# A change to a kernel

A Trainium2 kernel in raw Bass. Each change is traced through the code before it is run; then its result is given, and at the end why.

## The inputs

From the reference program:

~~~python
kernel_name = 'mk_hybrid_d1_jaxref_r8_c911b9'
~~~

The reference program's inputs, by name, type and shape:

~~~text
L0_attn_a_x: float32 [4, 512, 256]
L0_attn_a_norm_w: float32 [256]
L0_attn_a_in_proj_w: float32 [512, 256]
L0_attn_a_conv_w: float32 [4, 256, 256]
L0_attn_a_conv_b: float32 [256]
L0_attn_a_x_proj_w: float32 [96, 256]
L0_attn_a_dt_proj_w: float32 [256, 64]
L0_attn_a_dt_proj_b: float32 [256]
L0_attn_a_A_log: float32 [256, 16]
L0_attn_a_D: float32 [256]
L0_attn_a_out_proj_w: float32 [256, 256]
L0_attn_b_W_in: float32 [256, 1312]
L0_attn_b_A_log: float32 [64]
L0_attn_b_dt_bias: float32 [64]
L0_attn_b_B_norm_bias: float32 [1, 64]
L0_attn_b_C_norm_bias: float32 [1, 64]
L0_attn_b_W_out: float32 [512, 256]
L0_ffn_router_w: float32 [256, 8]
L0_ffn_router_b: float32 [8]
L0_ffn_expert_w: float32 [8, 256, 256]
L0_ffn_expert_b: float32 [8, 256]
L0_ffn_proj_w: float32 [256, 256]
L0_ffn_proj_b: float32 [256]
L0_ffn_norm_w: float32 [256]
~~~

## The kernel

This version passes the check below. Parts that the changes do not touch are left out, as marked.

~~~python
from contextlib import ExitStack
import concourse.bass as bass
import numpy as np
# ... lines 4 to 9 stand in the diff
P = 128
NB = 4
T = 512
D = 256
KD = D // P
TB = T // P
NT = NB * TB
LN_EPS = 1e-5
class Chain:
    def __init__(self, eng, sem, per):
        self.eng, self.sem, self.per, self.base, self.k = eng, sem, per, 0, 0
# ... lines 21 to 27 left out
        assert self.k == self.per, (self.k, self.per)
def bc_last(ap, n):
# ... lines 30 to 36 stand in the diff
    Z = (6, 10)
    with ExitStack() as ctx:
        def sb(name, shape, dt=F32):
            return ctx.enter_context(nc.sbuf_tensor("m_" + name, shape, dt))
        def ps(name, shape):
            return ctx.enter_context(nc.psum_tensor("m_" + name, shape, F32))
        def sem(name):
            return ctx.enter_context(nc.semaphore("m_" + name))
# ... lines 45 to 49 left out
        norm_w = sb("norm_w", [P, KD])
# ... lines 51 to 63 left out
        half = sb("half", [P, TB])
# ... lines 65 to 74 left out
        sp_l = sb("sp_l", [P, KD, T])
        sz = sb("sz", [P, 2, KD, T])
        xs = sb("xs", [P, 2, KD, T])
        delta = sb("delta", [P, 2, KD, T])
        u = sb("u", [P, 2, KD, T])
        bc3 = sb("bc3", [3 * 2 * NS, 2, T], BF16)
# ... lines 81 to 89 stand in the diff
        Bps = ps("Bps", [P, 2, T])
        Cps = ps("Cps", [P, 2, T])
# ... lines 92 to 100 left out
        s_bs = sem("bias_step")
# ... lines 102 to 135 left out
        s_g = sem("g_ready")
# ... lines 137 to 141 left out
        def is_first(b):
            return isinstance(b, int) and b == 0
# ... lines 144 to 146 left out
        def _(sp):
            xv = x_dram.rearrange("b (t p) d -> b p t d", p=P)
            sp.dma_start(x_res[:, 0:TB, :], xv[0]).then_inc(s_x0, 16)
# ... lines 150 to 152 left out
            def rows(dst, src, sem):
                sp.dma_start(dst[:], src.rearrange("(k p) n -> p k n", p=P)).then_inc(sem, 16)
            column(norm_w, w["norm_w"], s_wn)
            rows(w_in, w["in_proj_w"], s_wi)
            sp.dma_start(w_conv[:], w["conv_w"].rearrange("j (k p) n -> p j k n", p=P)).then_inc(s_wc, 16)
            column(conv_b, w["conv_b"], s_wc)
            rows(w_xp, w["x_proj_w"], s_wx)
            sp.dma_start(w_dt[:], w["dt_proj_w"]).then_inc(s_wd, 16)
# ... lines 161 to 171 stand in the diff
            nc.gpsimd.memset(half[:], -0.5).then_inc(s_half, 1)
            nc.gpsimd.memset(eps[:], LN_EPS).then_inc(s_half, 1)
            pool.wait_ge(s_half, 2)
            chain.link(nc.gpsimd.memset(ident[:], 0.0))
            nc.gpsimd.affine_select(out=ident[:], in_=ident[:], compare_op=ALU.not_equal, fill=1.0, base=0,
# ... lines 177 to 179 left out
            def scales(b):
                pool_chain.begin(b)
                pool.wait_ge(s_var, b + 1)
                if not is_first(b):
                    pool.wait_ge(s_h, b)
                pool_chain.link(nc.gpsimd.tensor_tensor(ms[:], var[:], eps[:], ALU.add))
                pool_chain.link(nc.gpsimd.tensor_tensor(rstd[:], ms[:], half[:], ALU.pow))
                pool_chain.link(nc.gpsimd.tensor_tensor(ms[:], var[:], rstd[:], ALU.mult))
                pool_chain.link(nc.gpsimd.tensor_tensor(ms[:], ms[:], rstd[:], ALU.mult))
                pool_chain.link(nc.gpsimd.tensor_tensor(ms[:], ms[:], eps[:], ALU.add))
                pool_chain.link(nc.gpsimd.tensor_tensor(r2[:], ms[:], half[:], ALU.pow))
                nc.gpsimd.tensor_tensor(r2[:], r2[:], rstd[:], ALU.mult).then_inc(s_r2, 1)
                pool_chain.end()
            def residual(b, rows):
                pool.wait_ge(s_xn, b + 1)
                pool.wait_ge(s_h, b + 1)
# ... lines 196 to 201 stand in the diff
                ins = nc.gpsimd.affine_select(out=sel[:], in_=sel[:], compare_op=ALU.not_equal, fill=1.0,
                                              base=-2 * NS * part, pattern=[[-1, 2 * NS], [0, P]],
                                              channel_multiplier=1)
                if part < 2:
# ... lines 206 to 211 stand in the diff
        @block.tensor
        def _(pe):
# ... lines 214 to 266 left out
            pieces = {3: transposes,
# ... lines 268 to 294 left out
            def out_proj(b, fronts):
                pe.wait_ge(s_g, b + 1)
# ... lines 297 to 305 left out
            def sequence(b, ahead):
                for n in range(NS):
# ... lines 308 to 323 left out
                    if ahead and n in pieces:
                        pieces[n](b + 1)
                if not ahead:
                    accumulate(b, NS - 1)
# ... lines 328 to 335 stand in the diff
            broadcast_C(0, 0)
# ... lines 337 to 342 left out
        def _(act):
            def take_hT(b):
                if is_first(b):
                    act.wait_ge(s_wn, 16)
                for k in range(KD):
                    act.wait_ge(s_full, full(b, HT + k))
                    nc.scalar.activation(hT[:, k, :], front[(HT + k) % 2][:], ACT.Copy,
                                         scale=norm_w[:, k:k + 1]).then_inc(s_hT, 1)
            def take_xc(b, k):
                act.wait_ge(s_full, full(b, XC + k))
                nc.scalar.activation(xc[:, k, CT - 1:], front[(XC + k) % 2][:], ACT.Copy).then_inc(s_xc, 1)
            def take_z(b, k):
                act.wait_ge(s_full, full(b, Z[k]))
                nc.scalar.activation(sz[:, b % 2, k, :], front[Z[k] % 2][:], ACT.Silu).then_inc(s_sz, 1)
            def take_conv(b, k):
# ... lines 358 to 360 left out
                nc.scalar.activation(xs[:, b % 2, k, :], front[(CV + k) % 2][:], ACT.Silu,
                                     bias=conv_b[:, k:k + 1]).then_inc(s_xs, 1)
            def take_dlow(b):
                act.wait_ge(s_full, full(b, DBC))
                nc.scalar.activation(dlow[:], front[DBC % 2][0:R, :], ACT.Copy).then_inc(s_dlow, 1)
            def softplus(b):
# ... lines 367 to 369 left out
                nc.scalar.activation(sp_l[:], sp_e[:], ACT.Ln, bias=1.0).then_inc(s_spl, 1)
            pieces = {5: take_hT, 6: lambda b: take_xc(b, 0), 7: lambda b: take_xc(b, 1),
                      9: lambda b: take_conv(b, 0), 11: lambda b: (take_conv(b, 1), take_z(b, 0)),
                      13: take_dlow, 15: softplus}
            def sequence(b, ahead):
                for n in range(NS):
# ... lines 376 to 380 left out
                    for m in range(KD):
                        ins = nc.scalar.activation(dA[:, step % 3, m, :], delta[:, b % 2, m, :], ACT.Exp,
                                                   scale=a_neg[:, m, n:n + 1])
                    ins.then_inc(s_dA, 1)
                    if n == 1:
# ... lines 386 to 393 stand in the diff
            sequence(0, True)
# ... lines 395 to 398 left out
        def _(dve):
# ... lines 400 to 427 left out
            def split_bc(b):
# ... lines 429 to 434 left out
                nc.vector.tensor_tensor(bc3[2 * n:3 * n, b % 2, :], rest[n:2 * n, :], bc3[n:2 * n, b % 2, :],
                                        ALU.subtract).then_inc(s_bc3, 1)
# ... lines 437 to 452 left out
            pieces = {0: statistics, 2: normalise, 12: split_bc, 13: softplus_in}
# ... lines 454 to 460 left out
            def gate(b):
                dve.wait_ge(s_hcu, NS * (b + 1))
                for m in range(KD):
                    ins = nc.vector.scalar_tensor_tensor(y2[:, m, :], xs[:, b % 2, m, :], d_skip[:, m:m + 1],
                                                         yps[:, m, :], ALU.mult, ALU.add)
# ... lines 466 to 472 stand in the diff
                    dve.wait_ge(s_o, KD * b + j + 1)
                    rows = x_res[:, bass.ds(TB * b + 2 * j, 2), :]
                    nc.vector.tensor_tensor(rows, rows, front[1 - j][:].rearrange("p (t d) -> p t d", t=2),
                                            ALU.add).then_inc(s_xo, 1)
            def sequence(b, ahead):
                for n in range(NS):
# ... lines 479 to 500 left out
                    if ahead and n in pieces:
                        pieces[n](b + 1)
                if not ahead:
                    gate(b)
# ... lines 505 to 514 stand in the diff
            dve.wait_ge(s_wa, 32)
            sequence(0, True)
# ... lines 517 to 519 left out
class FfnBiases:
    def __init__(self, nc, ctx, w):
        E = w["router_w"].shape[1]
        self.w, self.E = w, E
        self.PB, self.RB = E * D, E * D + D
        self.n = E * D + D + E
        self.parts = ctx.enter_context(nc.sbuf_tensor("bias_parts", [96, self.n], BF16))
        self.loaded = ctx.enter_context(nc.semaphore("biases_loaded"))
        self.ready = ctx.enter_context(nc.semaphore("bias_parts_cleared"))
        self.whole = None
    def load(self, sp):
        w, PB, RB = self.w, self.PB, self.RB
        sp.dma_start(self.whole[0:1, 0:PB], w["expert_b"].rearrange("e d -> (e d)").unsqueeze(0)).then_inc(self.loaded, 16)
        sp.dma_start(self.whole[0:1, PB:RB], w["proj_b"].unsqueeze(0)).then_inc(self.loaded, 16)
        sp.dma_start(self.whole[0:1, RB:], w["router_b"].unsqueeze(0)).then_inc(self.loaded, 16)
def split_bias(nc, dve, bias, step):
    whole, parts = bias.whole, bias.parts
    dve.wait_ge(bias.loaded, 48)
    dve.wait_ge(bias.ready, 1)
    nc.vector.tensor_copy(parts[0:1], whole[0:1]).then_inc(step, 1)
    dve.wait_ge(step, 1)
    nc.vector.tensor_tensor(whole[32:33], whole[0:1], parts[0:1], ALU.subtract).then_inc(step, 1)
    dve.wait_ge(step, 2)
    nc.vector.tensor_copy(parts[32:33], whole[32:33]).then_inc(step, 1)
    dve.wait_ge(step, 3)
    nc.vector.tensor_tensor(parts[64:65], whole[32:33], parts[32:33], ALU.subtract)
class FfnSignals:
    EB = 2
    def __init__(self, nc, ctx, w):
        E = w["router_w"].shape[1]
        self.experts = [ctx.enter_context(nc.semaphore(f"experts_{j}_loaded")) for j in range(E // self.EB)]
# ... lines 551 to 590 stand in the diff
        eps = sb("eps", [P, TB])
        rms_eps = sb("rms_eps", [P, 1])
# ... lines 593 to 595 left out
        mv = sb("mv", [P, TB, 2])
        ve = sb("ve", [P, TB])
# ... lines 598 to 603 stand in the diff
        rank = sb("rank", [P, 2, E])
        picked = sb("picked", [P, E])
        mid = sb("mid", [P, 2])
        th = sb("th", [P, 2, E])
        wt = sb("wt", [P, E])
        gate = sb("gate", [P, 2, E])
# ... lines 610 to 614 left out
        ss = sb("ss", [P, 2])
# ... lines 616 to 618 left out
        hps = ps("hps", [P, NBANK, EB * D])
        zps = ps("zps", [P, KD, P])
        rps = ps("rps", [P, 2, E])
        cps = ps("cps", [P, KD, P])
        ops = ps("ops", [P, D])
        s_const = sem("constants_ready")
        s_var = sem("var_ready")
        s_rstd = sem("rstd_ready")
        s_pool = sem("pool_step")
# ... lines 628 to 633 stand in the diff
        s_th = sem("tanh_ready")
        s_gate = sem("gate_ready")
        s_h = sem("experts_full")
        s_s = sem("silu_ready")
# ... lines 638 to 647 left out
        def is_first(t):
            return isinstance(t, int) and t == 0
        @block.sync
        def _(sp):
            if load_now:
                weights.load(sp)
        @block.gpsimd
        def _(pool):
            nc.gpsimd.memset(half[:], -0.5).then_inc(s_const, 1)
            nc.gpsimd.memset(eps[:], LN_EPS).then_inc(s_const, 1)
# ... lines 658 to 665 stand in the diff
            def scales(g):
                pool.wait_ge(s_var, g + 1)
                chain.link(nc.gpsimd.tensor_tensor(ve[:], mv[:, :, 1], eps[:], ALU.add))
                nc.gpsimd.tensor_tensor(rstd[:], ve[:], half[:], ALU.pow).then_inc(s_rstd, 1)
            def rms(tile, q):
# ... lines 671 to 673 left out
                nc.gpsimd.tensor_tensor(rr[:, q:q + 1], ms[:, q:q + 1], half[:, 0:1], ALU.pow).then_inc(s_rr, 1)
# ... lines 675 to 690 left out
        def _(pe):
            def turn_z(tile, q):
                pe.wait_ge(s_z, tile + 1)
                if not is_first(tile):
                    pe.wait_ge(s_zT, tile)
# ... lines 696 to 698 left out
            def router(tile, q):
                pe.wait_ge(s_zT, tile + 1)
                if is_first(tile):
                    pe.wait_ge(signals.router, LOADED)
                for k in range(KD):
                    nc.tensor.matmul(rps[:, q, :], zT[:, q, k, :], w_r[:, k, :], start=(k == 0), stop=False)
                nc.tensor.matmul(rps[:, q, :], ones[:], bias3[:, RB:], start=False, stop=True).then_inc(s_r, 1)
            def experts(tile, q, j):
# ... lines 707 to 718 stand in the diff
                for k in range(KD):
                    mm = nc.tensor.transpose(cps[:, k, :], acc[:, q, k * P:(k + 1) * P], ident[:])
                mm.then_inc(s_ct, 1)
            def project(tile, q):
# ... lines 723 to 725 left out
                else:
                    pe.wait_ge(signals.proj, LOADED)
                for k in range(KD):
                    nc.tensor.matmul(ops[:], cT[:, q, k, :], w_p[:, k, :], start=(k == 0), stop=False)
                nc.tensor.matmul(ops[:], ones[:], bias3[:, PB:RB], start=False, stop=True).then_inc(s_o, 1)
            def group(g, last):
                for t in range(TB):
# ... lines 733 to 735 left out
                    for j in range(NBANK):
                        experts(tile, q, j)
                        if j == 1 and not (last and t == TB - 1):
# ... lines 739 to 741 left out
                        if j == 3 and started:
                            project(tile - 1, (t - 1) % 2)
# ... lines 744 to 750 stand in the diff
                group(g, False)
            group(NB - 1, True)
        @block.scalar
# ... lines 754 to 759 stand in the diff
                nc.scalar.activation(th[:, q, :], lg[:, q, :], ACT.Tanh, bias=mid[:, q:q + 1],
                                     scale=-2.0).then_inc(s_th, 1)
            def silu(tile, q, j):
                act.wait_ge(s_h, NBANK * tile + j + 1)
# ... lines 764 to 775 stand in the diff
                    tile, q = TB * g + t, t % 2
                    started = not (is_first(g) and t == 0)
# ... lines 778 to 796 left out
        def _(dve):
# ... lines 798 to 806 left out
            def normalise(tile, t, g):
                if t == 0:
                    dve.wait_ge(s_rstd, g + 1)
# ... lines 810 to 815 stand in the diff
                nc.vector.tensor_tensor(above[:], other, own, ALU.is_lt)
                chain.link(nc.vector.tensor_tensor(equal[:], other, own, ALU.is_equal))
                chain.link(nc.vector.tensor_tensor(equal[:], equal[:], before[:], ALU.mult))
                chain.link(nc.vector.tensor_tensor(above[:], above[:], equal[:], ALU.add))
                chain.link(nc.vector.tensor_reduce(rank[:, q, :], above[:], AX, ALU.add))
                nc.vector.scalar_tensor_tensor(picked[:], rank[:, q, :], 2.0, lg[:, q, :], ALU.is_lt, ALU.mult,
                                               accum_out=mid[:, q:q + 1]).then_inc(s_mid, 1)
            def weigh(tile, q):
                dve.wait_ge(s_th, tile + 1)
# ... lines 825 to 835 stand in the diff
                        ins = nc.vector.tensor_scalar(acc[:, q, :], s[:, q, e, :], gate[:, q, e:e + 1], None,
                                                      ALU.mult)
                    else:
                        ins = nc.vector.scalar_tensor_tensor(acc[:, q, :], s[:, q, e, :], gate[:, q, e:e + 1],
                                                             acc[:, q, :], ALU.mult, ALU.add)
                    if e < E - 1:
                        chain.link(ins)
                ins.then_inc(s_acc, 1)
            def add_input(tile, q, t):
                dve.wait_ge(s_o, tile + 1)
                nc.vector.tensor_tensor(y[:, q, :], ops[:], z[:, t, :], ALU.add).then_inc(s_y, 1)
            def finish(tile, q):
                dve.wait_ge(s_rr, tile + 1)
                if is_first(tile):
                    dve.wait_ge(signals.norm, LOADED)
# ... lines 851 to 853 left out
                nc.vector.tensor_tensor(x_res[:, tile, :], x_res[:, tile, :], o[:, q, :], ALU.add).then_inc(s_x, 1)
            def group(g, last):
                chain.begin(g)
                chain.base = chain.base + 1
                for t in range(TB):
                    tile, q = TB * g + t, t % 2
                    started = not (is_first(g) and t == 0)
                    if not (last and t == TB - 1):
                        normalise(tile + 1, (t + 1) % TB, g + (t + 1) // TB)
                    if t == TB - 2 and not last:
                        statistics(g + 1)
                    route(tile, q)
# ... lines 866 to 872 stand in the diff
                    finish(tile - 1, (t - 1) % 2)
                    add_input(tile, q, t)
                    finish(tile, q)
# ... lines 876 to 885 stand in the diff
        H, DI, NS = w["A_log"].shape[0], w["W_out"].shape[0], w["B_norm_bias"].shape[1]
        self.w_in = ctx.enter_context(nc.sbuf_tensor("s_w_in", [P, KD, w["W_in"].shape[1]], F32))
        self.w_out = ctx.enter_context(nc.sbuf_tensor("s_w_out", [P, DI // P, D], F32))
        self.row = ctx.enter_context(nc.sbuf_tensor("s_row", [P, 2 * H + 2 * NS], F32))
        self.H, self.NS = H, NS
        self.loaded = ctx.enter_context(nc.semaphore("s_weights_loaded"))
        self.n_loads = 5 + KD
    def load(self, sp):
        w, row, H, NS, loaded = self.w, self.row, self.H, self.NS, self.loaded
        for n, name in enumerate(("A_log", "dt_bias")):
            sp.dma_start(row[:, n * H:(n + 1) * H], w[name].partition_broadcast(P)).then_inc(loaded, 16)
        for n, name in enumerate(("B_norm_bias", "C_norm_bias")):
            sp.dma_start(row[:, 2 * H + n * NS:2 * H + (n + 1) * NS],
                         w[name].rearrange("g n -> (g n)").partition_broadcast(P)).then_inc(loaded, 16)
        for k in range(KD):
            sp.dma_start(self.w_in[:, k], w["W_in"][k * P:(k + 1) * P, :]).then_inc(loaded, 16)
        sp.dma_start(self.w_out[:], w["W_out"].rearrange("(g p) n -> p g n", p=P)).then_inc(loaded, 16)
def phase_ssd(nc, x_res, ident, weights):
    w, w_in, w_out, row = weights.w, weights.w_in, weights.w_out, weights.row
    H = w["A_log"].shape[0]
    DI = w["W_out"].shape[0]
    HP = DI // H
    NS = w["B_norm_bias"].shape[1]
# ... lines 909 to 913 left out
    NG = DI // P
    ST = NG
# ... lines 916 to 920 left out
    with ExitStack() as ctx:
        def sb(name, shape, dt=F32):
            return ctx.enter_context(nc.sbuf_tensor("s_" + name, shape, dt))
        def ps(name, shape):
            return ctx.enter_context(nc.psum_tensor("s_" + name, shape, F32))
        def sem(name):
            return ctx.enter_context(nc.semaphore("s_" + name))
# ... lines 928 to 931 left out
        half = sb("half", [P, 2 * TB])
# ... lines 933 to 935 left out
        ones = sb("ones", [P, P])
        tri = sb("tri", [P, P])
        tri_c = sb("tri_c", [P, NC, Q])
        after = sb("after", [P, NC, Q])
# ... lines 940 to 951 left out
        zT = sb("zT", [P, KD, T])
# ... lines 953 to 994 left out
        y2 = sb("y2", [P, NG, P])
# ... lines 996 to 1006 left out
        s_const = sem("constants_ready")
# ... lines 1008 to 1015 left out
        s_zT = sem("zT_ready")
# ... lines 1017 to 1025 left out
        s_g = sem("g_ready")
# ... lines 1027 to 1057 left out
        ZT, RE, XP, CUM, QS, WC, BCT, CBT, HC, EC = 0, 2, 6, 11, 12, 13, 17, 18, 19, 20
        ZP = (10, 14, 15, 16)
# ... lines 1060 to 1066 left out
        def is_first(n):
            return isinstance(n, int) and n == 0
# ... lines 1069 to 1075 left out
        def _(pool):
# ... lines 1077 to 1085 left out
            def scales(b):
                chain.begin(b)
                pool.wait_ge(s_var, b + 1)
                chain.link(nc.gpsimd.tensor_tensor(ve[:], mv[:, :, 1], eps[:], ALU.add))
                nc.gpsimd.tensor_tensor(rstd[:], ve[:], half[:, 0:TB], ALU.pow).then_inc(s_rstd, 1)
# ... lines 1091 to 1158 left out
        def _(pe):
            def claim(b, use):
                last = use - 2 if is_first(b) else use - 1
# ... lines 1162 to 1167 left out
            def turn_zn(b, k):
                pe.wait_ge(s_zn, b + 1)
                bank = claim(b, ZT + k)
# ... lines 1171 to 1173 left out
            def token_proj(b, t, use, cols):
                bank = claim(b, use)
# ... lines 1176 to 1185 left out
            def project_z(b, g):
                bank = claim(b, ZP[g])
# ... lines 1188 to 1207 left out
            def turn_bc(b):
                pe.wait_ge(s_br, b + 1)
                bank = claim(b, BCT)
# ... lines 1211 to 1214 left out
            def c_dot_b(b):
                pe.wait_ge(s_bT, 4 * (b + 1))
                bank = claim(b, CBT)
# ... lines 1218 to 1222 left out
            def running_decay(b):
                bank = claim(b, HC)
# ... lines 1225 to 1234 left out
            pieces = {(2, 0): lambda b: turn_zn(b, 0), (2, 1): lambda b: turn_zn(b, 1),
# ... lines 1236 to 1318 left out
            def sequence(b, ahead):
                for t in range(TB):
                    tile = TB * b + t
                    started = not (is_first(b) and t == 0)
                    for j in range(ST):
                        piece = [pieces.get((ST * t + j, i)) if ahead else None for i in range(2)]
# ... lines 1325 to 1363 left out
        def _(act):
# ... lines 1365 to 1396 left out
            def take_bc(b):
                act.wait_ge(s_f, full(b, BCT))
                bank = front(b, BCT)
# ... lines 1400 to 1411 left out
            pieces = {(2, 0): lambda b: take_zT(b, 0), (2, 1): lambda b: take_zT(b, 1),
# ... lines 1413 to 1435 left out
            def square(tile):
                act.wait_ge(s_y, tile + 1)
                if not is_first(tile):
                    act.wait_ge(s_tail, tile)
                nc.scalar.activation(y2[:], y[:], ACT.Square).then_inc(s_y2, 1)
            def sequence(b, ahead):
                for t in range(TB):
                    tile = TB * b + t
                    started = not (is_first(b) and t == 0)
                    for j in range(ST):
                        piece = [pieces.get((ST * t + j, i)) if ahead else None for i in range(2)]
# ... lines 1447 to 1467 left out
        def _(dve):
# ... lines 1469 to 1522 left out
            def rotate(b):
# ... lines 1524 to 1532 left out
                nc.vector.tensor_tensor(br[:, :, :, NR:], rt[:, 2], rt[:, 3], ALU.add).then_inc(s_br, 1)
# ... lines 1534 to 1574 left out
            def carry_states(b, tile, t, pair):
# ... lines 1576 to 1585 left out
                for c in range(NC):
                    for i in range(2):
# ... lines 1588 to 1592 left out
                        nc.vector.scalar_tensor_tensor(st[:, g, (slot + 1) % (2 * NC), :], st[:, g, slot, :],
                                                       ecs[:, b % 2, g, at:at + 1], sps[:, i, c, :], ALU.mult,
                                                       ALU.add).then_inc(s_rs, 1)
            def combine(b, tile, t):
                dve.wait_ge(s_yo, tile + 1)
                nc.vector.tensor_tensor(y[:], ops[:], ecs[:, b % 2, :, t * P:(t + 1) * P],
                                        ALU.mult).then_inc(s_t1, 1)
                dve.wait_ge(s_t1, tile + 1)
                dve.wait_ge(s_Y, ST * (tile + 1))
                if not is_first(tile):
                    dve.wait_ge(s_tail, tile)
                nc.vector.tensor_tensor(y[:], yps[:, t % 2], y[:], ALU.add).then_inc(s_y, 1)
                dve.wait_ge(s_y, tile + 1)
                dve.wait_ge(s_sz, NG * (b + 1))
                nc.vector.tensor_tensor(gT[:], y[:], szT[:, b % 2, :, t * P:(t + 1) * P], ALU.mult).then_inc(s_gT, 1)
            def mean_square(tile):
                dve.wait_ge(s_tail, tile + 1)
                nc.vector.tensor_scalar(ms[:], mps[:, D:D + 1], 1.0 / DI, RMS_EPS, ALU.mult, ALU.add).then_inc(s_ms, 1)
            def update(tile):
                dve.wait_ge(s_rr, tile + 1)
                nc.vector.scalar_tensor_tensor(x_res[:, tile, :], mps[:, 0:D], rr[:], x_res[:, tile, :], ALU.mult,
                                               ALU.add).then_inc(s_x, 1)
            pieces = {(0, 1): statistics, (1, 0): normalise, (5, 0): raw, (7, 1): rates,
                      (8, 1): lambda b: (angles(b), seen_later(b)), (11, 1): rotate, (12, 1): mask_cb}
            def sequence(b, ahead):
                for t in range(TB):
                    tile = TB * b + t
                    for j in range(ST):
                        piece = [pieces.get((ST * t + j, i)) if ahead else None for i in range(2)]
# ... lines 1622 to 1645 left out
            dve.wait_ge(weights.loaded, 16 * weights.n_loads)
            dve.wait_ge(s_const, NCONST)
            nc.vector.tensor_tensor(strict.rearrange("p c t -> p (c t)"), tri_c[:].rearrange("p c t -> p (c t)"),
                                    ident[:], ALU.subtract).then_inc(s_mask, 1)
            dve.wait_ge(s_mask, 1)
            nc.vector.tensor_reduce(mask_st[:], strict.rearrange("p c t -> p t c"), AX, ALU.add).then_inc(s_mask, 1)
            nc.vector.tensor_reduce(mask_rs[:], after[:].rearrange("p c t -> p t c"), AX, ALU.add).then_inc(s_mask, 1)
# ... lines 1653 to 1656 left out
            for piece in pieces.values():
                if piece not in (statistics, normalise):
                    piece(0)
            prepare(0, 0, 0)
            sequence(0, True)
# ... lines 1662 to 1668 stand in the diff
        a = {n[len("L0_attn_a_"):]: v for n, v in ins.items() if n.startswith("L0_attn_a_")}
        s = {n[len("L0_attn_b_"):]: v for n, v in ins.items() if n.startswith("L0_attn_b_")}
# ... lines 1671 to 1688 stand in the diff
        def _(sp):
            sp.dma_start(out.rearrange("b (t p) d -> p (b t) d", p=P), x_res[:]).then_inc(stored, 16)
            sp.wait_ge(stored, 16)
_TURNED = ("L0_attn_a_in_proj_w", "L0_attn_a_x_proj_w", "L0_attn_a_dt_proj_w", "L0_attn_a_out_proj_w")
def kernel(**inputs):
# ... lines 1694 to 1698 left out
    arrays, aps = {}, {}
    for name, value in inputs.items():
        a = np.asarray(value)
        a = np.ascontiguousarray(a.T if name in _TURNED else a)
# ... lines 1703 to 1708 stand in the diff
~~~

## The check

Each version is built for the chip and then run in the instruction-level simulator with its race detector on. The run must end, and the outputs must be finite and agree with the reference within bounds. A version can fail by a data race, a semaphore race, a deadlock, NaN or inf, wrong values, a read of memory that it has not written, or a refusal by the build. The simulator fills memory that was never written with NaN and refuses most reads of bytes that still belong to an earlier tile. The race detector takes semaphore waits and drains, with what follows from them, as order. Queue order serves between TensorE's matmuls and transposes, except in the row-tile case below; on another engine it does not order a compute instruction's write after an earlier compute instruction's read, whatever the distance. It also counts as data races, when nothing orders them, two engines on one PSUM bank and 32-partition quadrant, reads included; two matmuls from different row tiles of one tiling mode into one bank and quadrant; and two Pool instructions in which different Q7 cores both read or both write the same 16 partitions, the cores being counted from each operand's start partition. A wait on an engine's compute instruction covers its earlier compute instructions. Most reads of SBUF or PSUM bytes last written under another tensor's name are refused, padding included.

## Change 1, to the kernel above

~~~diff
--- before.py
+++ after.py
@@ -4,6 +4,7 @@
 from concourse import mybir
 F32 = mybir.dt.float32
 BF16 = mybir.dt.bfloat16
+F16 = mybir.dt.float16
 ALU = mybir.AluOpType
 ACT = mybir.ActivationFunctionType
 AX = mybir.AxisListType.X
@@ -30,7 +31,7 @@
     return ap.unsqueeze(len(ap.shape)).to_broadcast(list(ap.shape) + [n])
 def bc_mid(ap, n):
     return ap.unsqueeze(1).to_broadcast([ap.shape[0], n] + list(ap.shape[1:]))
-def phase_mamba(nc, x_res, ident, w, x_dram, load_later, bias):
+def phase_mamba(nc, x_res, ident, w, x_dram, load_later, bias, split):
     NS, R = 16, 64
     CT = 4
     HT, XC, CV, DBC, DT, NF = 0, 2, 4, 7, 8, 11
@@ -81,9 +82,10 @@
         dA = sb("dA", [P, 3, KD, T])
         bx = sb("bx", [P, 2, KD, T])
         hs = sb("hs", [P, 2, KD, T])
-        hc = sb("hc", [P, 3, KD, T])
+        place = split.whole[:].rearrange("p j k e n -> p (j k e n)")
+        hc = place[:, 0:3 * KD * T].rearrange("p (i k t) -> p i k t", i=3, k=KD)
         y2 = sb("y2", [P, KD, T])
-        g = sb("g", [P, KD, T])
+        g = place[:, 3 * KD * T:4 * KD * T].rearrange("p (k t) -> p k t", k=KD)
         bias.whole = sb("bias_whole", [33, bias.n])
         front = [ps(f"front{j}", [P, T]) for j in range(2)]
         yps = ps("yps", [P, KD, T])
@@ -161,11 +163,13 @@
             column(dt_b, w["dt_proj_b"], s_wd)
             rows(a_log, w["A_log"], s_wa)
             column(d_skip, w["D"], s_wa)
+            split.load(sp)
+            bias.load(sp)
             for b in range(1, NB):
                 sp.dma_start(x_res[:, b * TB:(b + 1) * TB, :], xv[b]).then_inc(s_x, 16)
             rows(w_out, w["out_proj_w"], s_wo)
-            bias.load(sp)
             load_later(sp)
+            split.keep(sp)
         @block.gpsimd
         def _(pool):
             chain = Chain(pool, s_pool, 4)
@@ -196,6 +200,7 @@
                 nc.gpsimd.tensor_tensor(rows, rows, xn[:], ALU.add).then_inc(s_res, 1)
             scales(0)
             residual(0, x_res[:, 0:TB, :])
+            split.constants()
             nc.gpsimd.memset(bias.parts[:], 0.0).then_inc(bias.ready, 1)
             chain.link(nc.gpsimd.memset(sel[:], 0.0))
             for part in range(3):
@@ -206,6 +211,7 @@
                     chain.link(ins)
             ins.then_inc(s_sel, 1)
             chain.end()
+            split.take_root(pool)
             with pool.Fori(1, NB) as b:
                 scales(b)
                 residual(b, x_res[:, bass.ds(TB * b, TB), :])
@@ -328,8 +334,10 @@
                     out_proj(b, NB)
             pe.wait_ge(s_id, 1)
             pe.wait_ge(s_pad, 1)
-            for piece in pieces.values():
+            for n, piece in pieces.items():
                 piece(0)
+                if n == 7:
+                    split.add_up(pe, Bps[:, 0, :])
             pe.wait_ge(s_sel, 1)
             broadcast_B(0, 0)
             broadcast_B(0, 1)
@@ -386,8 +394,12 @@
                         take_z(b, 1)
                     if ahead and n in pieces:
                         pieces[n](b + 1)
-            for piece in pieces.values():
+            for n, piece in pieces.items():
                 piece(0)
+                if n == 7:
+                    split.square(act)
+                if n == 9:
+                    split.high(act)
             act.wait_ge(s_wa, 32)
             nc.scalar.activation(a_exp[:], a_log[:], ACT.Exp).then_inc(s_ae, 1)
             act.wait_ge(s_a, 1)
@@ -466,7 +478,7 @@
                 ins.then_inc(s_y2, 1)
                 dve.wait_ge(s_y2, b + 1)
                 dve.wait_ge(s_sz, KD * (b + 1))
-                nc.vector.tensor_tensor(g[:], y2[:], sz[:, b % 2], ALU.mult).then_inc(s_g, 1)
+                nc.vector.tensor_tensor(g, y2[:], sz[:, b % 2], ALU.mult).then_inc(s_g, 1)
             def add_output(b):
                 dve.wait_ge(s_res, b + 1)
                 for j in range(KD):
@@ -505,10 +517,16 @@
                     add_output(b)
             statistics(0)
             normalise(0)
-            split_bias(nc, dve, bias, s_bs)
+            split.take_total(dve, Bps[:, 0, :])
+            split.scales(dve)
+            split.low(dve, 0)
+            split.low(dve, 1)
             split_bc(0)
             softplus_in(0)
+            split.low(dve, 2)
+            split.low(dve, 3)
             step_size(0)
+            split_bias(nc, dve, bias, s_bs)
             inject(0, 0)
             dve.wait_ge(s_ae, 1)
             nc.vector.tensor_scalar(a_neg[:], a_exp[:], -1.0, None, ALU.mult).then_inc(s_a, 1)
@@ -551,40 +569,131 @@
         self.router = ctx.enter_context(nc.semaphore("router_loaded"))
         self.proj = ctx.enter_context(nc.semaphore("proj_loaded"))
         self.norm = ctx.enter_context(nc.semaphore("norm_loaded"))
+        self.whole_experts = ctx.enter_context(nc.semaphore("whole_experts_loaded"))
+        self.split = ctx.enter_context(nc.semaphore("experts_split"))
+        self.kept = ctx.enter_context(nc.semaphore("experts_kept"))
+class ExpertScale:
+    NORM, Z_UP = 2.0 ** 14, 2.0 ** 10
+    def __init__(self, nc, ctx):
+        self.back = ctx.enter_context(nc.sbuf_tensor("scale_back", [P, 1], F32))
 class FfnWeights:
-    def __init__(self, nc, ctx, w, signals, turn):
-        E = w["router_w"].shape[1]
-        self.w, self.signals, self.turn = w, signals, turn
-        def sb(name, shape):
-            return ctx.enter_context(nc.sbuf_tensor(f"f{turn}_{name}", shape, F32))
-        self.w_e = sb("w_e", [P, KD, E, D])
+    def __init__(self, nc, ctx, w, signals, kept, turn):
+        E, EB = w["router_w"].shape[1], signals.EB
+        self.w, self.signals, self.kept, self.turn = w, signals, kept, turn
+        def sb(name, shape, dt=F32):
+            return ctx.enter_context(nc.sbuf_tensor(f"f{turn}_{name}", shape, dt))
+        self.parts = sb("parts", [P, E // EB, 2, KD, EB * D], F16)
         self.w_r = sb("w_r", [P, KD, E])
         self.w_p = sb("w_p", [P, KD, D])
         self.norm_w = sb("norm_w", [P, D])
     def load(self, sp):
-        w, signals, EB = self.w, self.signals, self.signals.EB
+        w, signals = self.w, self.signals
         sp.dma_start(self.w_r[:], w["router_w"].rearrange("(k p) e -> p k e", p=P)).then_inc(signals.router, 16)
-        for j, loaded in enumerate(signals.experts):
-            for k in range(KD):
-                sp.dma_start(self.w_e[:, k, EB * j:EB * (j + 1)],
-                             w["expert_w"].rearrange("e (k p) n -> k p e n", p=P)[k, :, EB * j:EB * (j + 1)]
-                             ).then_inc(loaded, 16)
+        if self.turn == 2:
+            for j, loaded in enumerate(signals.experts):
+                sp.dma_start(self.parts[:, j], self.kept[j]).then_inc(loaded, 16)
         sp.dma_start(self.w_p[:], w["proj_w"].rearrange("(k p) n -> p k n", p=P)).then_inc(signals.proj, 16)
         sp.dma_start(self.norm_w[:], w["norm_w"].partition_broadcast(P)).then_inc(signals.norm, 16)
-def phase_ffn(nc, x_res, ident, bias, weights, load_now, tag):
+class ExpertSplit:
+    def __init__(self, nc, ctx, weights, scale, bias):
+        self.nc, self.weights, self.scale, self.bias = nc, weights, scale, bias
+        self.signals, self.NB_ = weights.signals, len(weights.signals.experts)
+        E, EB = bias.E, weights.signals.EB
+        def sb(name, shape):
+            return ctx.enter_context(nc.sbuf_tensor("split_" + name, shape, F32))
+        def sem(name):
+            return ctx.enter_context(nc.semaphore("split_" + name))
+        self.whole = sb("whole", [P, E // EB, KD, EB, D])
+        self.squares = sb("squares", [P, E // EB])
+        self.ones = sb("ones", [P, P])
+        self.total = sb("total", [P, 1])
+        self.root = sb("root", [P, 1])
+        self.half = sb("half", [P, 1])
+        self.up = sb("up", [P, 1])
+        self.up_all = sb("up_all", [P, 1])
+        self.s_const = sem("constants_ready")
+        self.s_sq = sem("squares_ready")
+        self.s_sum = sem("sum_full")
+        self.s_step = sem("vector_step")
+        self.s_root = sem("root_ready")
+        self.s_hi = sem("hi_ready")
+    def load(self, sp):
+        for j in range(self.NB_):
+            for k in range(KD):
+                e = slice(j * self.signals.EB, (j + 1) * self.signals.EB)
+                sp.dma_start(self.whole[:, j, k], self.weights.w["expert_w"].rearrange(
+                    "e (k p) n -> k p e n", p=P)[k, :, e]).then_inc(self.signals.whole_experts, 16)
+    def keep(self, sp):
+        sp.wait_ge(self.signals.split, self.NB_)
+        for j in range(self.NB_):
+            sp.dma_start(self.weights.kept[j], self.weights.parts[:, j]).then_inc(self.signals.kept, 16)
+        sp.wait_ge(self.signals.kept, 16 * self.NB_)
+    def constants(self):
+        self.nc.gpsimd.memset(self.ones[:], 1.0).then_inc(self.s_const, 1)
+        self.nc.gpsimd.memset(self.half[:], -0.5).then_inc(self.s_const, 1)
+    def square(self, act):
+        act.wait_ge(self.signals.whole_experts, 16 * self.NB_ * KD)
+        for j in range(self.NB_):
+            ins = self.nc.scalar.activation(
+                self.weights.parts[:, j, 0].rearrange("p k n -> p (k n)"),
+                self.whole[:, j].rearrange("p k e n -> p (k e n)"), ACT.Square, accum_out=self.squares[:, j:j + 1])
+        ins.then_inc(self.s_sq, 1)
+    def add_up(self, pe, bank):
+        pe.wait_ge(self.s_const, 2)
+        pe.wait_ge(self.s_sq, 1)
+        self.nc.tensor.matmul(bank[:, 0:self.NB_], self.ones[:], self.squares[:], start=True,
+                              stop=True).then_inc(self.s_sum, 1)
+        self.bank = bank
+    def take_total(self, dve, bank):
+        dve.wait_ge(self.s_sum, 1)
+        self.nc.vector.tensor_reduce(self.total[:], bank[:, 0:self.NB_], AX, ALU.add).then_inc(self.s_step, 1)
+        dve.wait_ge(self.s_step, 1)
+        self.nc.vector.tensor_scalar(self.total[:], self.total[:], 1e-30, None, ALU.max).then_inc(self.s_step, 1)
+    def take_root(self, pool):
+        pool.wait_ge(self.s_const, 2)
+        pool.wait_ge(self.s_step, 2)
+        self.nc.gpsimd.tensor_tensor(self.root[:], self.total[:], self.half[:], ALU.pow).then_inc(self.s_root, 1)
+    def scales(self, dve):
+        norm, z_up = self.scale.NORM, self.scale.Z_UP
+        dve.wait_ge(self.s_root, 1)
+        self.nc.vector.scalar_tensor_tensor(self.scale.back[:], self.total[:], 1.0 / (norm * z_up), self.root[:],
+                                            ALU.mult, ALU.mult)
+        self.nc.vector.tensor_scalar(self.up_all[:], self.root[:], norm * z_up, None, ALU.mult)
+        self.nc.vector.tensor_scalar(self.up[:], self.root[:], norm, None, ALU.mult).then_inc(self.s_step, 1)
+        dve.wait_ge(self.s_step, 3)
+        dve.wait_ge(self.bias.loaded, 48)
+        experts = self.bias.whole[0:1, 0:self.bias.PB]
+        self.nc.vector.tensor_scalar(experts, experts, self.up_all[0:1], None, ALU.mult).then_inc(self.s_step, 1)
+        dve.wait_ge(self.s_step, 4)
+    def high(self, act):
+        act.wait_ge(self.s_step, 3)
+        for j in range(self.NB_):
+            self.nc.scalar.activation(self.weights.parts[:, j, 0].rearrange("p k n -> p (k n)"),
+                                      self.whole[:, j].rearrange("p k e n -> p (k e n)"), ACT.Copy,
+                                      scale=self.up[:]).then_inc(self.s_hi, 1)
+    def low(self, dve, j):
+        dve.wait_ge(self.s_hi, j + 1)
+        self.nc.vector.scalar_tensor_tensor(
+            self.weights.parts[:, j, 1].rearrange("p k n -> p (k n)"),
+            self.whole[:, j].rearrange("p k e n -> p (k e n)"), self.up[:],
+            self.weights.parts[:, j, 0].rearrange("p k n -> p (k n)"), ALU.mult,
+            ALU.subtract).then_inc(self.signals.split, 1)
+def phase_ffn(nc, x_res, ident, bias, weights, scale, load_now, tag):
     RMS_EPS = 1e-6
     E, EB = bias.E, weights.signals.EB
     signals, LOADED = weights.signals, 16 * weights.turn
     NBANK = E // EB
+    used = []
     PB, RB, bias3 = bias.PB, bias.RB, bias.parts
-    w_e, w_r, w_p, norm_w = weights.w_e, weights.w_r, weights.w_p, weights.norm_w
+    w_r, w_p, norm_w = weights.w_r, weights.w_p, weights.norm_w
     with ExitStack() as ctx:
         def sb(name, shape, dt=F32):
             return ctx.enter_context(nc.sbuf_tensor(tag + name, shape, dt))
         def ps(name, shape):
             return ctx.enter_context(nc.psum_tensor(tag + name, shape, F32))
         def sem(name):
-            return ctx.enter_context(nc.semaphore(tag + name))
+            used.append(nc.alloc_semaphore(name=tag + name))
+            return used[-1]
         ones = sb("ones", [96, P], BF16)
         before = sb("before", [P, E, E])
         half = sb("half", [P, TB])
@@ -598,6 +707,8 @@
         rstd = sb("rstd", [P, TB])
         z = sb("z", [P, TB, D])
         zT = sb("zT", [P, 2, KD, P])
+        zh = sb("zh", [P, 2, KD, P], F16)
+        zl = sb("zl", [P, 2, KD, P], F16)
         lg = sb("lg", [P, 2, E])
         above = sb("above", [P, E, E])
         equal = sb("equal", [P, E, E])
@@ -628,6 +739,7 @@
         s_z = sem("z_ready")
         s_zt = sem("z_turned")
         s_zT = sem("zT_ready")
+        s_zl = sem("zl_ready")
         s_r = sem("logits_full")
         s_v = sem("vector_step")
         s_mid = sem("mid_ready")
@@ -658,8 +770,10 @@
             nc.gpsimd.memset(rms_eps[:], RMS_EPS).then_inc(s_const, 1)
             nc.gpsimd.memset(per_d[:], 1.0 / D).then_inc(s_const, 1)
             nc.gpsimd.memset(ones[:], 1.0).then_inc(s_const, 1)
+            nc.gpsimd.memset(ss[:], 0.0).then_inc(s_const, 1)
+            nc.gpsimd.memset(mid[:], 0.0).then_inc(s_const, 1)
             nc.gpsimd.memset(before[:], 1.0).then_inc(s_const, 1)
-            pool.wait_ge(s_const, 6)
+            pool.wait_ge(s_const, 8)
             nc.gpsimd.affine_select(out=before[:], in_=before[:], compare_op=ALU.is_gt, fill=0.0, base=0,
                                     pattern=[[1, E], [-1, E]], channel_multiplier=0).then_inc(s_const, 1)
             chain = Chain(pool, s_pool, 1 + 2 * TB)
@@ -707,12 +821,15 @@
                 if not is_first(tile):
                     pe.wait_ge(s_s, NBANK * tile + j - NBANK + 1)
                 else:
-                    pe.wait_ge(signals.experts[j], LOADED * KD)
+                    if load_now:
+                        pe.wait_ge(signals.experts[j], 16)
+                if j == 0:
+                    pe.wait_ge(s_zl, tile + 1)
                 cols = slice(EB * D * j, EB * D * (j + 1))
                 for k in range(KD):
-                    nc.tensor.matmul(hps[:, j, :], zT[:, q, k, :],
-                                     w_e[:, k, EB * j:EB * (j + 1), :].rearrange("p e n -> p (e n)"),
-                                     start=(k == 0), stop=False)
+                    for z_part, w_part in ((zh, 0), (zh, 1), (zl, 0)):
+                        nc.tensor.matmul(hps[:, j, :], z_part[:, q, k, :], weights.parts[:, j, w_part, k, :],
+                                         start=(k == 0 and z_part is zh and w_part == 0), stop=False)
                 nc.tensor.matmul(hps[:, j, :], ones[:], bias3[:, cols], start=False, stop=True).then_inc(s_h, 1)
             def turn_combined(tile, q):
                 pe.wait_ge(s_acc, tile + 1)
@@ -744,7 +861,7 @@
                 if last:
                     turn_combined(tile, q)
                     project(tile, q)
-            pe.wait_ge(s_const, 7)
+            pe.wait_ge(s_const, 9)
             turn_z(0, 0)
             group(0, False)
             with pe.Fori(1, NB - 1) as g:
@@ -754,6 +871,7 @@
         def _(act):
             def take_zT(tile, q):
                 act.wait_ge(s_zt, tile + 1)
+                nc.scalar.activation(zh[:, q], zps[:], ACT.Copy, scale=scale.Z_UP)
                 nc.scalar.activation(zT[:, q], zps[:], ACT.Copy).then_inc(s_zT, 1)
             def tanh(tile, q):
                 act.wait_ge(s_mid, tile + 1)
@@ -764,12 +882,14 @@
                 if not (isinstance(tile, int) and tile < 2):
                     act.wait_ge(s_acc, tile - 1)
                 nc.scalar.activation(s[:, q, EB * j:EB * (j + 1), :].rearrange("p e n -> p (e n)"),
-                                     hps[:, j, :], ACT.Silu).then_inc(s_s, 1)
+                                     hps[:, j, :], ACT.Silu, scale=scale.back[:]).then_inc(s_s, 1)
             def take_cT(tile, q):
                 act.wait_ge(s_ct, tile + 1)
                 nc.scalar.activation(cT[:, q], cps[:], ACT.Copy).then_inc(s_cT, 1)
             def square(tile, q):
                 act.wait_ge(s_y, tile + 1)
+                if is_first(tile):
+                    act.wait_ge(s_const, 9)
                 nc.scalar.activation(sq[:], y[:, q, :], ACT.Square, accum_out=ss[:, q:q + 1]).then_inc(s_ss, 1)
             def group(g, last):
                 for t in range(TB):
@@ -810,6 +930,8 @@
                 nc.vector.tensor_scalar(z[:, t, :], x_res[:, tile, :], mv[:, t, 0:1], rstd[:, t:t + 1],
                                         ALU.subtract, ALU.mult).then_inc(s_z, 1)
             def route(tile, q):
+                if is_first(tile):
+                    dve.wait_ge(s_const, 9)
                 dve.wait_ge(s_r, tile + 1)
                 chain.link(nc.vector.tensor_scalar(lg[:, q, :], rps[:, q, :], -0.5, None, ALU.mult))
                 other, own = bc_mid(lg[:, q, :], E), bc_last(lg[:, q, :], E)
@@ -825,11 +947,17 @@
                 chain.link(nc.vector.tensor_scalar(wt[:], th[:, q, :], 0.5, 0.5, ALU.mult, ALU.add))
                 nc.vector.scalar_tensor_tensor(gate[:, q, :], rank[:, q, :], 2.0, wt[:], ALU.is_lt,
                                                ALU.mult).then_inc(s_gate, 1)
-            def combine(tile, q):
+            def rest_of_z(tile, q):
+                dve.wait_ge(s_zT, tile + 1)
+                nc.vector.scalar_tensor_tensor(zl[:, q], zT[:, q], scale.Z_UP, zh[:, q], ALU.mult,
+                                               ALU.subtract).then_inc(s_zl, 1)
+            def combine(tile, q, ahead):
                 if not (isinstance(tile, int) and tile < 2):
                     dve.wait_ge(s_ct, tile - 1)
                 dve.wait_ge(s_gate, tile + 1)
                 for e in range(E):
+                    if e == 2 * EB and ahead:
+                        rest_of_z(tile + 1, 1 - q)
                     if e % EB == 0:
                         dve.wait_ge(s_s, NBANK * tile + e // EB + 1)
                     if e == 0:
@@ -866,7 +994,7 @@
                     if not (is_first(g) and t < 2):
                         finish(tile - 2, q)
                     weigh(tile, q)
-                    combine(tile, q)
+                    combine(tile, q, not (last and t == TB - 1))
                     if started:
                         add_input(tile - 1, (t - 1) % 2, (t - 1) % TB)
                 if last:
@@ -876,10 +1004,12 @@
             chain.begin(0)
             statistics(0)
             normalise(0, 0, 0)
+            rest_of_z(0, 0)
             group(0, False)
             with dve.Fori(1, NB - 1) as g:
                 group(g, False)
             group(NB - 1, True)
+    nc.clear_and_free_semaphores(used)
 class SsdWeights:
     def __init__(self, nc, ctx, w):
         self.w = w
@@ -1662,7 +1792,7 @@
             with dve.Fori(1, NB - 1) as b:
                 sequence(b, True)
             sequence(NB - 1, False)
-def hybrid_block(nc, ins, out):
+def hybrid_block(nc, ins, kept, out):
     with ExitStack() as ctx:
         x_res = ctx.enter_context(nc.sbuf_tensor("x_res", [P, NT, D], F32))
         ident = ctx.enter_context(nc.sbuf_tensor("ident", [P, P], F32))
@@ -1671,18 +1801,21 @@
         f = {n[len("L0_ffn_"):]: v for n, v in ins.items() if n.startswith("L0_ffn_")}
         bias = FfnBiases(nc, ctx, f)
         signals = FfnSignals(nc, ctx, f)
+        scale = ExpertScale(nc, ctx)
         with ExitStack() as before_ffn2:
             ssd = SsdWeights(nc, before_ffn2, s)
             with ExitStack() as before_ssd:
-                ffn1 = FfnWeights(nc, before_ssd, f, signals, 1)
+                ffn1 = FfnWeights(nc, before_ssd, f, signals, kept, 1)
                 def load_later(sp):
                     ffn1.load(sp)
                     ssd.load(sp)
-                phase_mamba(nc, x_res, ident, a, a["x"], load_later, bias)
-                phase_ffn(nc, x_res, ident, bias, ffn1, False, "f1_")
+                with ExitStack() as first:
+                    split = ExpertSplit(nc, first, ffn1, scale, bias)
+                    phase_mamba(nc, x_res, ident, a, a["x"], load_later, bias, split)
+                phase_ffn(nc, x_res, ident, bias, ffn1, scale, False, "f1_")
             phase_ssd(nc, x_res, ident, ssd)
-        ffn2 = FfnWeights(nc, ctx, f, signals, 2)
-        phase_ffn(nc, x_res, ident, bias, ffn2, True, "f2_")
+        ffn2 = FfnWeights(nc, ctx, f, signals, kept, 2)
+        phase_ffn(nc, x_res, ident, bias, ffn2, scale, True, "f2_")
         stored = ctx.enter_context(nc.semaphore("stored"))
         block = ctx.enter_context(nc.Block())
         @block.sync
@@ -1703,6 +1836,8 @@
         arrays["in_" + name] = a
         aps[name] = nc.dram_tensor("in_" + name, a.shape, mb.dt.from_np(a.dtype), kind="ExternalInput").ap()
     out = nc.dram_tensor("out_x", (NB, T, D), F32, kind="ExternalOutput").ap()
-    hybrid_block(nc, aps, out)
+    E = inputs["L0_ffn_expert_w"].shape[0]
+    kept = nc.dram_tensor("kept", (E // FfnSignals.EB, P, 2, KD, FfnSignals.EB * D), F16, kind="Internal").ap()
+    hybrid_block(nc, aps, kept, out)
     r = run_bass_kernel_spmd(nc, [arrays], core_ids=[0])
     return r.results[0]["out_x"]
~~~

### Trace

1. Hunks in order.
- F16 is added, and `phase_mamba` takes `split`.
- `hc` and `g` become views of `split.whole`.
- SP issues `split.load` and `bias.load` early and ends with `split.keep`.
- Pool gains `constants` and `take_root`.
- PE gains `add_up` into `Bps[:, 0, :]`.
- ACT gains `square` and `high`.
- DVE gains `take_total`, `scales` and four `low`, and `split_bias` moves after them.
- `FfnWeights` holds fp16 `parts` in place of `w_e`, and turn 2 reloads them from DRAM `kept`.
- The FFN gains `zh`, `zl`, `s_zl`, two memsets (`ss`, `mid`), the counts 8 and 9, and three fp16 matmuls per k. Silu gains a scale, and the semaphores move to `alloc_semaphore` with one final clear.

2. Shapes. `EB` is 2, and the printed `j == 3` branch gives at least four banks. The listed layout fits E = 8: `whole` is 4·2·2·256 = 4096 fp32 per partition. `hc` takes 3·2·512 = 3072 of them and `g` the remaining 1024, so the views fill it exactly. `parts` is 4·2·2·512 fp16 = 16 KiB, the size of the old `w_e`. `whole` is 16 KiB and replaces `hc` (12 KiB) and `g` (4 KiB). What is left is `split.ones`, 512 B, and a few columns. In the FFN, `zh` and `zl` add 1 KiB each. The growth is small.

3. Can the prologue deadlock? PE `add_up` waits for `s_const` 2 and `s_sq` 1. ACT `square` follows `take_xc(0, 1)` and needs only 8 loads, 16·4·2 = 128, which SP issues without a wait in the printed lines. PE must have filled XC+1 by its entry 7; ACT takes that bank at its own entry 7, so a later PE entry would be odd. Most of the PE dictionary, including key 7, is left out.

4. After `s_sum`, DVE raises `s_step` to 1, then 2. Pool `take_root` waits for 2 and raises `s_root`. Before that Pool needs `s_xn` 1 and `s_h` 1; `s_xn` is named for the normalised input, which precedes `take_total` on DVE, and the line raising `s_h` is not printed. DVE `scales` reaches 3, which releases ACT `high`, and 4 after `bias.loaded` 48, which SP now loads early. ACT `high` comes after `take_conv(0, 0)`, and nothing in the chain up to step 3 waits on `high`. DVE `low(0)` and `low(1)` wait for `s_hi` 1 and 2. No cycle appears.

5. Does the `Bps` bank clash? PE writes it, DVE reads it after `s_sum`, and `broadcast_B(0, 0)` writes it again later. The broadcast needs `bc3`, signalled by `s_bc3` after `take_total` on DVE. Its wait is in left-out lines, but the data dependency demands one.

6. ACT writes `parts[:, j, 0]` twice, in `square` and in `high`. Between them lie `s_sq` 1, `s_sum`, `s_root` and `s_step` 3, and ACT waits on the last. That orders the writes. `low` reads behind `s_hi`.

7. Do later `hc` writes overtake the reads of `whole`? Queue order on DVE does not order a write after an earlier read. `split_bias` now follows `low(3)` and contains `dve.wait_ge(step, 1)`, whose increment comes from a DVE instruction issued after every `low`. That wait covers the four reads on DVE. ACT's reads are covered by `s_hi` 4. PE later reads `hc` and `g` under the same tensor name, written first by DVE. This closes with the moved call.

8. `scales`: `back`, `up_all` and `up` are written, then `wait_ge(s_step, 3)` covers all three before the bias row is scaled. Step 4 is awaited before `split_bias` reads the row. `bias.ready` and `bias.loaded` are still awaited.

9. `keep`: SP waits for `split` 4, so both halves are final, then stores four blocks and waits for `kept` 64. The f2 load reads DRAM after that wait on the same sequencer. `kept[j]` and `parts[:, j]` are both [128, 2, 2, 512]. In f2 `experts[j]` receives 16 and the wait asks 16. In f1 there is no wait, since `parts` was finished in the earlier block and SP awaited `split` there.

10. Values. up = 2^14/‖W‖ keeps each weight at or below 16384. A normalised row of 256 has |z| under 16, so `zh` stays under 16384 too, inside fp16. The sum is scaled by 2^24/‖W‖, and so is the bias row. `back` is total·root/2^24 = ‖W‖/2^24, applied by Silu. The dropped product is `zl` by the low weight, about 2^-22 relative. Only the k = 0, `zh`, part 0 matmul has start set, so the bank's bits are cleared once, as the Trainium skill's PSUM page requires for one group.

11. Ordering of `zh`, `zl`. ACT writes `zh`, then `zT` with the increment; DVE `rest_of_z` waits for `s_zT`, and PE at j = 0 waits for `s_zl` tile+1. Could ACT overwrite `zh[q]` for tile+2 too early? It waits for `s_zt` of tile+2, a PE transpose issued during tile+1 after j = 0 there. PE order covers the experts of tile, and `s_zl` tile+2 covers the DVE reads. For `zl[1-q]`, DVE waits for `s_zT` of tile+1, which follows `turn_z(tile+1)` on PE and hence the experts of tile−1.

12. Does `rest_of_z(tile+1)` at e = 4 stall? It needs `turn_z(tile+1)`, which PE issues around j = 1 of tile, and `normalise(tile+1)`, done earlier on DVE. ACT's `take_zT` position is left out. Only a place behind `square(tile-1)`, which waits for `add_input` after `combine`, would lock it. For tile 0, `rest_of_z(0, 0)` precedes the group and needs only the first transpose. The last tile passes `ahead` False.

13. Constants: five old memsets, two new and `before` give 8; the select gives 9. PE, the first `route` and the first `square` wait for 9, so the memsets precede the accumulator writes. `squares` has no memset, but each column is written by its own accumulator output before PE reads it.

14. Clears: `clear_and_free_semaphores(used)` runs after the ExitStack, hence after the Block has exited. What the builder orders around it is not printed and is not guessed at. Operands are legal: Pool touches SBUF only, fp16 matmuls write fp32 PSUM, and each output is one 2 KiB bank.

15. No printed line yields a fault. The riskiest new access is DVE writing `hc` over `split.whole`, closed by `dve.wait_ge(step, 1)` in the moved `split_bias`. Residual doubt lies in the semaphore clear and in the unseen PE and ACT piece positions. The forecast is that the version passes.

Verdict before the run: it passes the check (chance of passing: 72 in 100).

### Result

The version failed with a semaphore race.

~~~text
SemaphoreRace: Activation (I-7034) increments semaphore 169:s_a_exp_ready from 0 to 1 but is not ordered after Pool (I-4699), which cleared it: on hardware the increment may land before that and be discarded.
~~~

## Trying a fix

Step 14 left the clear open, and it is the fault. `s_a_exp_ready` takes its `s_` prefix from `phase_ssd`. Pool (I-4699) is likely the clear that `nc.clear_and_free_semaphores(used)` issues after `f1_`. It frees number 169, `phase_ssd` takes it, and Activation (I-7034) raises it with no wait behind that clear. A repair needs order between clear and reuse. The `nc.semaphore` context, which the change dropped only in `phase_ffn`, served every phase before. `stored`, allocated after `f2_`, has the same exposure; restoring the context mends both.

~~~diff
--- before.py
+++ after.py
@@ -684,5 +684,4 @@
     signals, LOADED = weights.signals, 16 * weights.turn
     NBANK = E // EB
-    used = []
     PB, RB, bias3 = bias.PB, bias.RB, bias.parts
     w_r, w_p, norm_w = weights.w_r, weights.w_p, weights.norm_w
@@ -693,6 +692,5 @@
             return ctx.enter_context(nc.psum_tensor(tag + name, shape, F32))
         def sem(name):
-            used.append(nc.alloc_semaphore(name=tag + name))
-            return used[-1]
+            return ctx.enter_context(nc.semaphore(tag + name))
         ones = sb("ones", [96, P], BF16)
         before = sb("before", [P, E, E])
@@ -1010,5 +1008,4 @@
                 group(g, False)
             group(NB - 1, True)
-    nc.clear_and_free_semaphores(used)
 class SsdWeights:
     def __init__(self, nc, ctx, w):
~~~

The same context released these semaphores in the version that passed, and `phase_mamba` still uses it ahead of `f1_`, where no race was reported. Both reuses, in `phase_ssd` and by `stored`, return to that form. The number of live semaphores per phase stays the same and no buffer changes. The remaining risk is a second fault that the first hid, in the `f2_` reload, the fp16 ordering or the values. Chance of passing: 85 in 100.

The patched version stopped with an error in the simulator.

~~~text
RuntimeError: Attempt to wait on semaphore #160 f2_ss_ready but uncleared and last updated by m_hc_ready
~~~

### A second try, on top of the first

The first try had the cause right, but its patch fell short: the race is gone only because the clear is gone. The new message says that `f2_ss_ready` waits on semaphore #160, last updated by `m_hc_ready` and never cleared. So leaving an `nc.semaphore` context does not clear the number. The change adds six semaphores in `ExpertSplit`, three in `FfnSignals` and one per `phase_ffn`, so a number of `phase_mamba` likely comes round again in `f2_`. The clear after `f1_` gave `phase_ssd` clean numbers and has to stay. What it lacked was order towards the engines that reuse them. The repair restores allocation and clear and puts an all-engine barrier directly behind the clear, inside `phase_ffn`, so that `phase_ssd` and `stored` are both covered.

~~~diff
--- before.py
+++ after.py
@@ -684,4 +684,5 @@
     signals, LOADED = weights.signals, 16 * weights.turn
     NBANK = E // EB
+    used = []
     PB, RB, bias3 = bias.PB, bias.RB, bias.parts
     w_r, w_p, norm_w = weights.w_r, weights.w_p, weights.norm_w
@@ -692,5 +693,6 @@
             return ctx.enter_context(nc.psum_tensor(tag + name, shape, F32))
         def sem(name):
-            return ctx.enter_context(nc.semaphore(tag + name))
+            used.append(nc.alloc_semaphore(name=tag + name))
+            return used[-1]
         ones = sb("ones", [96, P], BF16)
         before = sb("before", [P, E, E])
@@ -1008,4 +1010,6 @@
                 group(g, False)
             group(NB - 1, True)
+    nc.clear_and_free_semaphores(used)
+    nc.all_engine_barrier()
 class SsdWeights:
     def __init__(self, nc, ctx, w):
~~~

Pool reaches the barrier after its clear, and Activation passes it before raising `s_a_exp_ready`, so the increment is ordered behind the clear; SP is held in the same way before `stored`. The barrier stands outside every Block, where all engines arrive once. The new risks are the barrier call, which no printed line uses, and a number still uncleared in `f2_` if the numbers freed after `f1_` do not suffice. Faults in `f2_` that neither run reached also remain possible. Chance of passing: 80 in 100.

The patched version passed the check.

The run confirms that clear plus barrier passes, f2 reload included; the patched version was not run on a chip. The patch cures the fault and keeps the clear at the end of `phase_ffn`. It holds all engines after each FFN. The barrier after `f2_` guards `stored`, a place no run tested alone. The first try looked at two reuses only, and a third stopped it: without the clear, `f2_ss_ready` waited on #160 uncleared. Its claim that the context "mends both" was not shown, since that run stopped in `f2_`, before `stored`. That a number returns because of the added semaphores is a guess at left-out allocations.

## Why change 1 failed

The rule that decides the case comes from the message: an increment that comes later than a clear of the same semaphore must be ordered after that clear. That engines run in parallel and synchronize only through semaphores is stated in the Trainium skill's architecture page, so a clear on Pool's stream holds nobody else. Before the change, `phase_ffn` took its semaphores from the `nc.semaphore` context and issued no clear of its own at its end.

The second run adds a rule: a reused number that an earlier phase left raised must also be cleared before it is waited on. Clear and order are both needed.

A chip would be exposed as well: the message says the increment may "be discarded" on hardware. A hang there is likely in the bad interleaving; not run.

The trace in hindsight. Step 14 went wrong. It looked at `clear_and_free_semaphores(used)` only backwards ("after the Block has exited") and set the rest aside: "What the builder orders around it is not printed". The forward side was never asked: freed numbers can be allocated again, and `phase_ssd(nc, x_res, ident, ssd)` follows at once with its own allocations, such as `s_const = sem("constants_ready")`. The printed code showed a clear-and-free with no barrier or wait behind it. Step 15 named the clear as residual doubt but still ranked `hc` over `split.whole` as the riskiest place. Its sentence "No printed line yields a fault" and its forecast of a pass were false.

Step 13's count holds: the printed old memsets make six including `before` (`pool.wait_ge(s_const, 6)`), two new ones make 8, and the select makes 9. Step 3 ends without settling when PE's entry 7 stands relative to ACT's, though the patched version keeps those lines and passes.

To carry over. Where a change frees and clears semaphores between phases, check that each engine that can increment a reused number in a later phase is ordered behind the clear, by a barrier or a wait; and before dropping such a clear, check that no later phase needs the number clean.
